# A change to a kernel

A Trainium2 kernel in Tile for eight cores. Each change is traced through the code before it is run; then its result is given, and at the end why.

## The inputs

From the reference program:

~~~python
kernel_name = 'mk_xattn_seq_d1_seqx_r2_5494d4'
~~~

The reference program's inputs, by name, type and shape, before any split over the cores:

~~~text
x: bfloat16 [8, 512, 512]
ctx_1024: bfloat16 [8, 120, 512]
L0_xattn_Wq: bfloat16 [512, 512]
L0_xattn_Wkv: bfloat16 [1024, 512]
L0_xattn_Wo: bfloat16 [512, 512]
L0_xattn_bo: bfloat16 [512]
L0_xattn_ln_q_g: bfloat16 [512]
L0_xattn_ln_q_b: bfloat16 [512]
L0_xattn_ln_kv_g: bfloat16 [512]
L0_xattn_ln_kv_b: bfloat16 [512]
L0_xattn_W1: bfloat16 [2048, 512]
L0_xattn_b1: bfloat16 [2048]
L0_xattn_W2: bfloat16 [512, 2048]
L0_xattn_b2: bfloat16 [512]
~~~

## The kernel

This version passes the check below.

~~~python
from concourse import mybir, bass
from concourse.libnrt import PhysicalAddress, get_dma_mask_from_physical, logical_to_physical_core_id
BF = mybir.dt.bfloat16
F32 = mybir.dt.float32
ALU = mybir.AluOpType
ACTF = mybir.ActivationFunctionType
AXX = mybir.AxisListType.X
AX = ("core_a", "core_b", "hbm")
D, H, HD, FF, NQ, NK = 512, 16, 32, 2048, 512, 120
EPS = 1e-5
SCALE = HD ** -0.5
def input_shard_spec():
    return {
        "x": (AX, None, None),
        "ctx_1024": (AX, None, None),
        "L0_xattn_Wkv": (AX, None),
        "L0_xattn_Wo": (AX, None),
        "L0_xattn_W1": (AX, None),
        "L0_xattn_W2": (None, AX),
    }
def kernel(tc, ins, outs):
    nc = tc.nc
    out = outs[0]
    W = {k[len("L0_xattn_"):]: v for k, v in ins.items() if k.startswith("L0_xattn_")}
    x_in, c_in = ins["x"], ins["ctx_1024"]
    groups = [list(range(8))]
    ET = mybir.EngineType
    with tc.sbuf_pool(name="sb", bufs=1) as p, tc.psum_pool(name="pS", bufs=3) as pS, \
            tc.psum_pool(name="pT", bufs=2) as pTp, tc.psum_pool(name="pG", bufs=3) as pG:
        def bank(pool, tag, dt=F32):
            return pool.tile([128, 512] if dt == F32 else [128, 1024], dt, name=tag, tag=tag)
        psS = lambda dt=F32: bank(pS, "psS", dt)
        psT = lambda dt=F32: bank(pTp, "psT", dt)
        psG = lambda dt=F32: bank(pG, "psG", dt)
        wq = p.tile([128, 4, 512], BF, name="wq")
        wkv = p.tile([128, 512], BF, name="wkv")
        wo = p.tile([64, 512], BF, name="wo")
        w1 = p.tile([128, 2, 512], BF, name="w1")
        w2 = p.tile([128, 4, 256], BF, name="w2")
        xs = p.tile([128, 4, 512], BF, name="xs")
        cs = p.tile([NK, 512], BF, name="cs")
        pr = [p.tile([8, 128], BF, name=f"pr{i}") for i in range(2)]
        pb = p.tile([16, 128], BF, name="pb")
        bo_b = p.tile([128, 512], BF, name="bo_b")
        b2_b = p.tile([128, 512], BF, name="b2_b")
        ident = p.tile([128, 128], BF, name="ident")
        mhalf = p.tile([128, 5], F32, name="mhalf")
        wkvt = p.tile([128, 4, 128], BF, name="wkvt")
        wot = p.tile([128, 4, 64], BF, name="wot")
        w1t = p.tile([128, 4, 256], BF, name="w1t")
        w2t = p.tile([128, 2, 512], BF, name="w2t")
        WQ = p.tile([128, 4, 4, 128], BF, name="WQ")
        WKV = p.tile([128, 8, 4, 128], BF, name="WKV")
        WO = p.tile([128, 8, 4, 64], BF, name="WO")
        W1 = p.tile([128, 8, 4, 256], BF, name="W1")
        W2 = p.tile([128, 8, 2, 512], BF, name="W2")
        gath = p.tile([128, 4, 8, 512], BF, name="gath")
        st = p.tile([128, 5, 6], F32, name="st")
        mv = p.tile([128, 5, 2], F32, name="mv")
        rs = p.tile([128, 5], F32, name="rs")
        xh = p.tile([128, 4, 512], BF, name="xh")
        ch = p.tile([NK, 512], BF, name="ch")
        prc = p.tile([128, 16], F32, name="prc")
        b1c = p.tile([128, 16], F32, name="b1c")
        xT = p.tile([128, 4, 512], BF, name="xT")
        cT = p.tile([128, 4, NK], BF, name="cT")
        qT = p.tile([128, 4, 512], BF, name="qT")
        kT = p.tile([128, 4, NK], BF, name="kT")
        v = p.tile([NK, 16, 33], BF, name="v")
        xb = p.tile([128, 4, 512], BF, name="xb")
        nmx = p.tile([128, 2, 2, 4, 4], BF, name="nmx")
        pT = p.tile([NK, 2, 16, 256], BF, name="pT")
        o = p.tile([128, 4, 512], BF, name="o")
        oT = p.tile([128, 4, 512], BF, name="oT")
        rden = p.tile([128, 4, 2, 8], F32, name="rden")
        x1 = p.tile([128, 4, 512], BF, name="x1")
        x1b = p.tile([128, 4, 512], BF, name="x1b")
        x1T = p.tile([128, 4, 512], BF, name="x1T")
        hT = p.tile([128, 16, 512], BF, name="hT")
        y = p.tile([128, 4, 512], BF, name="y")
        with tc.collective(replica_groups=groups, sems=10,
                           shared_outs=[t[:] for t in (WKV, WO, W1, W2, gath)]) as cc, \
                tc.manual_schedule(engines={ET.PE, ET.Activation, ET.DVE, ET.Pool}):
            wqv = W["Wq"][:, :].rearrange("(t p) c -> p t c", p=128)
            def par(eng, i, nm):
                eng.dma_start(out=pr[i // 2][4 * (i % 2):4 * (i % 2) + 4, :], in_=W[nm][:].rearrange("(a b) -> a b", b=128))
            nc.scalar.preload_act_table(ACTF.Exp)
            par(nc.gpsimd, 0, "ln_q_g")
            par(nc.gpsimd, 1, "ln_q_b")
            for t in range(2):
                nc.sync.dma_start(out=xs[:, t], in_=x_in[0, t * 128:(t + 1) * 128, :])
            nc.sync.dma_start(out=wkv[:], in_=W["Wkv"][:, :])
            nc.sync.dma_start(out=wq[:, 0:2], in_=wqv[:, 0:2])
            nc.sync.dma_start(out=cs[:], in_=c_in[0])
            nc.sync.dma_start(out=wq[:, 2:4], in_=wqv[:, 2:4])
            par(nc.sync, 2, "ln_kv_g")
            par(nc.sync, 3, "ln_kv_b")
            for t in range(2, 4):
                nc.sync.dma_start(out=xs[:, t], in_=x_in[0, t * 128:(t + 1) * 128, :])
            nc.gpsimd.memset(ident[:], 0.0)
            nc.gpsimd.affine_select(out=ident[:], in_=ident[:], compare_op=ALU.not_equal, fill=1.0, base=0,
                                    pattern=[[-1, 128]], channel_multiplier=1)
            nc.gpsimd.memset(mhalf[:], -0.5)
            nc.gpsimd.memset(v[:, :, 32:33], 1.0)
            def bcast(i, dst, src):
                inc = cc.remote_dma_broadcast_einops(
                    dst[:].rearrange("p r a b -> p r (a b)"), src[:].rearrange("p a b -> p (a b)"),
                    remote_sem=cc.sems[i], repeat="R p f -> S p R f")
                return lambda: cc.wait_inc(cc.sems[i], inc, acquire=[dst[:]])
            def stats(i, src, n):
                nc.vector.bn_stats(st[:n, i], src)
                nc.vector.bn_aggr(mv[:n, i], st[:n, i])
            def rstd(lo, hi, n):
                nc.gpsimd.tensor_scalar(rs[:n, lo:hi], mv[:n, lo:hi, 1], EPS, None, ALU.add)
                nc.gpsimd.tensor_tensor(rs[:n, lo:hi], rs[:n, lo:hi], mhalf[:n, lo:hi], ALU.pow)
            def norm(i, dst, src, n):
                nc.vector.tensor_scalar(dst, src, mv[:n, i, 0:1], rs[:n, i:i + 1], ALU.subtract, ALU.mult)
            def affine(eng, dst, src, g, b):
                if eng == "a":
                    nc.scalar.activation(dst, src, ACTF.Identity, bias=prc[:, b:b + 1], scale=prc[:, g:g + 1])
                else:
                    nc.vector.tensor_scalar(dst, src, prc[:, g:g + 1], prc[:, b:b + 1], ALU.mult, ALU.add)
            ps = psG(BF)
            for k in range(4):
                nc.tensor.transpose(ps[:, k * 128:(k + 1) * 128], wkv[:, k * 128:(k + 1) * 128], ident[:])
            nc.scalar.copy(wkvt[:].rearrange("p a b -> p (a b)"), ps[:, :512])
            def par_columns(i):
                ps = psT(BF)
                nc.tensor.transpose(ps[:, :8], pr[i][:], ident[:8, :8])
                nc.scalar.copy(prc[:, 8 * i:8 * i + 8], ps[:, :8])
            stats(0, xs[:, 0], 128)
            rstd(0, 1, 128)
            stats(1, xs[:, 1], 128)
            rstd(1, 2, 128)
            norm(0, xh[:, 0], xs[:, 0], 128)
            norm(1, xh[:, 1], xs[:, 1], 128)
            wait_kv = bcast(0, WKV, wkvt)
            stats(4, cs[:], NK)
            nc.gpsimd.dma_start(out=wo[:], in_=W["Wo"][:, :])
            nc.gpsimd.dma_start(out=w1[:], in_=W["W1"][:, :].rearrange("(t p) c -> p t c", p=128))
            rstd(4, 5, NK)
            nc.gpsimd.dma_start(out=w2[:], in_=W["W2"][:, :].rearrange("(t p) c -> p t c", p=128))
            nc.gpsimd.dma_start(out=pb[:], in_=W["b1"][:].rearrange("(a b) -> a b", b=128))
            def x_transposes(hf, pool, between):
                tl = [pool(BF) for _ in range(2)]
                for t in range(2):
                    if t:
                        between()
                    for k in range(4):
                        c0 = (k % 2) * 256 + t * 128
                        nc.tensor.transpose(tl[k // 2][:, c0:c0 + 128], xh[:, 2 * hf + t, k * 128:(k + 1) * 128], ident[:])
                return tl
            def x_evacuate(hf, tl, engs):
                for k in (0, 2, 1, 3):
                    affine(engs[k // 2], xT[:, k, hf * 256:(hf + 1) * 256], tl[k // 2][:, (k % 2) * 256:(k % 2 + 1) * 256],
                           k, 4 + k)
            def wq_transposes(m2, pool):
                ps = pool(BF)
                for mm in range(2):
                    for k in range(4):
                        nc.tensor.transpose(ps[:, (mm * 4 + k) * 128:(mm * 4 + k + 1) * 128],
                                            wq[:, 2 * m2 + mm, k * 128:(k + 1) * 128], ident[:])
                return WQ[:, 2 * m2:2 * m2 + 2], ps[:].rearrange("p (m k o) -> p m k o", m=2, k=4)
            dst, src = wq_transposes(0, psS)
            nc.scalar.copy(dst, src)
            tx = x_transposes(0, psS, lambda: par_columns(0))
            dst, src = wq_transposes(1, psG)
            x_evacuate(0, tx, "av")
            par_columns(1)
            norm(4, ch[:], cs[:], NK)
            nc.vector.tensor_copy(dst, src)
            def queries(hf, m2, eng, between=None):
                ps = psG()
                qs = slice(hf * 256, (hf + 1) * 256)
                for mm in range(2):
                    for k in (2, 3, 0, 1):
                        nc.tensor.matmul(ps[:, mm * 256:(mm + 1) * 256], lhsT=WQ[:, 2 * m2 + mm, k], rhs=xT[:, k, qs],
                                         start=k == 2, stop=k == 1)
                    if between and mm == 0:
                        between()
                dst, src = qT[:, 2 * m2:2 * m2 + 2, qs], ps[:].rearrange("p (m q) -> p m q", m=2)
                if eng == "a":
                    nc.scalar.mul(dst, src, SCALE)
                else:
                    nc.vector.tensor_scalar(dst, src, SCALE, None, ALU.mult)
            def keys(m2):
                ps = psT()
                for mm in range(2):
                    for k in range(4):
                        nc.tensor.matmul(ps[:, mm * 128:mm * 128 + NK], lhsT=WKV[:, 2 * m2 + mm, k], rhs=cT[:, k],
                                         start=k == 0, stop=k == 3)
                nc.scalar.copy(kT[:, 2 * m2:2 * m2 + 2], ps[:, :256].rearrange("p (m n) -> p m n", m=2)[:, :, :NK])
            def vals():
                ps = psG()
                for k in range(4):
                    nc.tensor.matmul(ps[:NK, :], lhsT=cT[:, k], rhs=WKV[:, 4:8, k], start=k == 0, stop=k == 3)
                nc.scalar.copy(v[:, :, :32], ps[:NK, :].rearrange("p (h d) -> p h d", h=16))
            def shard_wo():
                ps = psG(BF)
                for k in range(4):
                    nc.tensor.transpose(ps[:, k * 64:(k + 1) * 64], wo[:, k * 128:(k + 1) * 128], ident[:64, :64])
                nc.scalar.copy(wot[:].rearrange("p a b -> p (a b)"), ps[:, :256])
                return bcast(1, WO, wot)
            def shard_w1():
                ps = psG(BF)
                for k in range(4):
                    for t in range(2):
                        nc.tensor.transpose(ps[:, k * 256 + t * 128:k * 256 + (t + 1) * 128],
                                            w1[:, t, k * 128:(k + 1) * 128], ident[:])
                nc.scalar.copy(w1t[:].rearrange("p a b -> p (a b)"), ps[:])
                return bcast(2, W1, w1t)
            def shard_w2():
                ps = psG(BF)
                for f in range(2):
                    for t in range(4):
                        nc.tensor.transpose(ps[:, f * 512 + t * 128:f * 512 + (t + 1) * 128],
                                            w2[:, t, f * 128:(f + 1) * 128], ident[:])
                nc.vector.tensor_copy(w2t[:].rearrange("p a b -> p (a b)"), ps[:])
                return bcast(3, W2, w2t)
            def context():
                tl = [psT(BF), psG(BF)]
                for k in range(4):
                    nc.tensor.transpose(tl[k // 2][:, (k % 2) * 128:(k % 2) * 128 + NK], ch[:, k * 128:(k + 1) * 128],
                                        ident[:NK, :NK])
                for k in (0, 2, 1, 3):
                    affine("av"[k // 2], cT[:, k], tl[k // 2][:, (k % 2) * 128:(k % 2) * 128 + NK], 8 + k, 12 + k)
            queries(0, 0, "a", context)
            queries(0, 1, "a")
            stats(2, xs[:, 2], 128)
            rstd(2, 3, 128)
            stats(3, xs[:, 3], 128)
            rstd(3, 4, 128)
            wait_kv()
            keys(0)
            wait_o = shard_wo()
            wait_1 = shard_w1()
            nc.gpsimd.dma_start(out=bo_b[:], in_=W["bo"][:].partition_broadcast(128))
            nc.gpsimd.dma_start(out=b2_b[:], in_=W["b2"][:].partition_broadcast(128))
            pairs = [(hf, mp, jp) for hf in range(2) for mp in range(2) for jp in range(2)]
            def scores(i):
                hf, mp, jp = pairs[i]
                tl = [psS().rearrange("p (m t n) -> p m t n", m=2, t=2) for _ in range(2)]
                for mm in range(2):
                    for t in range(2):
                        q0 = hf * 256 + t * 128
                        for jj in range(2):
                            j = 2 * jp + jj
                            r = slice(32 * j, 32 * j + 32)
                            nc.tensor.matmul(tl[jj][:, mm, t, :NK], lhsT=qT[r, 2 * mp + mm, q0:q0 + 128],
                                             rhs=kT[r, 2 * mp + mm], start=True, stop=True)
                for jj in range(2):
                    nc.vector.tensor_reduce(nmx[:, hf, mp, 2 * jp + jj], tl[jj][:, :, :, :NK], axis=AXX, op=ALU.max,
                                            negate=True)
            def weights(i):
                hf, mp, jp = pairs[i]
                tl = [psT().rearrange("p (m q) -> p m q", m=2) for _ in range(2)]
                for mm in range(2):
                    for jj in range(2):
                        j = 2 * jp + jj
                        r = slice(32 * j, 32 * j + 32)
                        nc.tensor.matmul(tl[jj][:NK, mm], lhsT=kT[r, 2 * mp + mm],
                                         rhs=qT[r, 2 * mp + mm, hf * 256:(hf + 1) * 256], start=mm == 0, stop=False)
                for jj in range(2):
                    j = 2 * jp + jj
                    for c in range(4):
                        nc.tensor.matmul(tl[jj][:NK, c // 2, (c % 2) * 128:(c % 2 + 1) * 128],
                                         lhsT=nmx[:, hf, mp, j, c:c + 1].to_broadcast([128, NK]), rhs=ident[:],
                                         start=False, stop=c == 3)
                    h = 8 * mp + j
                    nc.scalar.activation(pT[:, hf, h:h + 5:4], tl[jj][:NK], ACTF.Exp)
            def values(hf, mp, pool=psG):
                pvs = []
                for t in range(2):
                    ps = pool()
                    pv = ps[:, :264].rearrange("p (h d) -> p h d", h=8)
                    pvs.append(pv)
                    for i in range(8):
                        nc.tensor.matmul(pv[:, i], lhsT=pT[:, hf, 8 * mp + i, t * 128:(t + 1) * 128], rhs=v[:, 8 * mp + i],
                                         start=True, stop=True)
                for t in range(2):
                    nc.vector.reciprocal(rden[:, 2 * hf + t, mp], pvs[t][:, :, 32])
                for t in range(2):
                    tt = 2 * hf + t
                    nc.vector.tensor_tensor(o[:, tt, mp * 256:(mp + 1) * 256].rearrange("p (h d) -> p h d", h=8),
                                            pvs[t][:, :, :32], rden[:, tt, mp].unsqueeze(2).to_broadcast([128, 8, 32]),
                                            ALU.mult)
            def o_transpose(t):
                pt = psG(BF)
                for k in range(4):
                    nc.tensor.transpose(pt[:, k * 128:(k + 1) * 128], o[:, t, k * 128:(k + 1) * 128], ident[:])
                nc.scalar.copy(oT[:, :, t * 128:(t + 1) * 128], pt[:, :512].rearrange("p (k q) -> p k q", k=4))
            def project(t):
                ps = psG()
                for m in range(4):
                    nc.tensor.matmul(ps[:], lhsT=oT[:, m, t * 128:(t + 1) * 128], rhs=WO[:, :, m], start=m == 0, stop=m == 3)
                nc.vector.tensor_tensor(x1[:, t], ps[:], xb[:, t], ALU.add)
                nc.gpsimd.tensor_tensor(x1b[:, t], x1[:, t], b2_b[:], ALU.add)
            def x1_transpose(t, eng):
                pt = psG(BF)
                for k in range(4):
                    nc.tensor.transpose(pt[:, k * 128:(k + 1) * 128], x1[:, t, k * 128:(k + 1) * 128], ident[:])
                dst, src = x1T[:, :, t * 128:(t + 1) * 128], pt[:, :512].rearrange("p (k q) -> p k q", k=4)
                if eng == "a":
                    nc.scalar.copy(dst, src)
                else:
                    nc.vector.tensor_copy(dst, src)
            norm(2, xh[:, 2], xs[:, 2], 128)
            scores(0)
            norm(3, xh[:, 3], xs[:, 3], 128)
            keys(1)
            def second():
                scores(1)
                weights(0)
            x_evacuate(1, x_transposes(1, psG, second), "av")
            for t in range(4):
                nc.gpsimd.tensor_tensor(xb[:, t], xs[:, t], bo_b[:], ALU.add)
            vals()
            scores(2)
            weights(1)
            queries(1, 0, "a")
            scores(3)
            weights(2)
            wait_2 = shard_w2()
            ps = psG(BF)
            nc.tensor.transpose(ps[:, :16], pb[:], ident[:16, :16])
            nc.scalar.copy(b1c[:], ps[:, :16])
            values(0, 0)
            scores(4)
            weights(3)
            queries(1, 1, "a")
            scores(5)
            weights(4)
            values(0, 1)
            scores(6)
            weights(5)
            o_transpose(0)
            o_transpose(1)
            scores(7)
            weights(6)
            wait_o()
            project(0)
            project(1)
            x1_transpose(0, "v")
            weights(7)
            nc.scalar.preload_act_table(ACTF.Silu)
            x1_transpose(1, "v")
            values(1, 0, psS)
            def ffn1(qs, f2):
                w = qs.stop - qs.start
                ps = psS()
                for ff in range(2):
                    for k in range(4):
                        nc.tensor.matmul(ps[:, ff * 256:ff * 256 + w], lhsT=W1[:, f2, k, ff * 128:(ff + 1) * 128],
                                         rhs=x1T[:, k, qs], start=k == 0, stop=k == 3)
                for ff in range(2):
                    f = 2 * f2 + ff
                    nc.scalar.activation(hT[:, f, qs], ps[:, ff * 256:ff * 256 + w], ACTF.Silu, bias=b1c[:, f:f + 1])
            def send(t, cols, parts):
                for arm in tc.SwitchCoreId([ET.Pool, ET.SP], n=512):
                    r = arm.logical % 8
                    base = arm.logical - r
                    phys = lambda k: logical_to_physical_core_id(base + k, arm.node_id_4)
                    me = arm.pa
                    rows = slice(t * 128, (t + 1) * 128)
                    if r == 0:
                        nc.sync.dma_start(out=out[0, rows, cols], in_=y[:, t, cols])
                    for i, lo, hi in parts:
                        sem = cc.sems[4 + i]
                        if lo <= r < hi:
                            tp = PhysicalAddress.from_phys(phys(0), arm.node_id_4)
                            cc.remote_dma(gath[:, t, r, cols], y[:, t, cols], remote_sem=sem, pid=tp.pnc,
                                          routing_id=tp.rid, dma_engine_mask=get_dma_mask_from_physical(me.phys, tp.phys))
                        elif r == 0:
                            n = sum(bin(get_dma_mask_from_physical(phys(k), me.phys)).count("1") for k in range(lo, hi))
                            cc.wait_inc(sem, n, acquire=[gath[:, t, lo:hi, cols]])
                            nc.sync.dma_start(out=out[lo:hi, rows, cols].rearrange("b p c -> p b c"),
                                              in_=gath[:, t, lo:hi, cols])
            def ffn2(t, cols, parts):
                ps = psT()
                w = cols.stop - cols.start
                for f in range(16):
                    nc.tensor.matmul(ps[:, :w], lhsT=hT[:, f, t * 128:(t + 1) * 128], rhs=W2[:, f // 2, f % 2, cols],
                                     start=f == 0, stop=f == 15)
                nc.vector.tensor_tensor(y[:, t, cols], ps[:, :w], x1b[:, t, cols], ALU.add)
                send(t, cols, parts)
            wait_1()
            first = slice(0, 256)
            ffn1(first, 0)
            values(1, 1)
            ffn1(first, 1)
            o_transpose(2)
            o_transpose(3)
            ffn1(first, 2)
            project(2)
            ffn1(first, 3)
            project(3)
            ffn1(first, 4)
            x1_transpose(2, "v")
            ffn1(first, 5)
            x1_transpose(3, "v")
            for f2 in range(6, 8):
                ffn1(first, f2)
            wait_2()
            full = slice(0, 512)
            ffn2(0, full, [(0, 1, 8)])
            ffn2(1, full, [(1, 1, 8)])
            for f2 in range(8):
                ffn1(slice(256, 384), f2)
            ffn2(2, full, [(2, 1, 8)])
            for f2 in range(8):
                ffn1(slice(384, 512), f2)
            ffn2(3, slice(0, 256), [(3, 1, 8)])
            ffn2(3, slice(256, 512), [(4, 1, 4), (5, 4, 8)])
~~~

## The check

Each version is built for the chip and then run in the instruction-level simulator with its race detector on. The run must end, and the outputs must be finite and agree with the reference within bounds. A version can fail by a data race, a semaphore race, a deadlock, NaN or inf, wrong values, a read of memory that it has not written, or a refusal by the build. The simulator fills memory that was never written with NaN and refuses most reads of bytes that still belong to an earlier tile. Tile gives a tile its slot at its first write; tiles of one tag take their slots in the order in which the code first writes them, while other ready work may be reordered; a deadlock over slots is found when the kernel is built. The race detector takes semaphore waits and drains, with what follows from them, as order. Queue order serves between TensorE's matmuls and transposes, except in the row-tile case below; on another engine it does not order a compute instruction's write after an earlier compute instruction's read, whatever the distance. It also counts as data races, when nothing orders them, two engines on one PSUM bank and 32-partition quadrant, reads included; two matmuls from different row tiles of one tiling mode into one bank and quadrant; and two Pool instructions in which different Q7 cores both read or both write the same 16 partitions, the cores being counted from each operand's start partition. A wait on an engine's compute instruction covers its earlier compute instructions. Most reads of SBUF or PSUM bytes last written under another tensor's name are refused, padding included.

## Change 1, to the kernel above

~~~diff
--- before.py
+++ after.py
@@ -68,7 +68,9 @@
         kT = p.tile([128, 4, NK], BF, name="kT")
         v = p.tile([NK, 16, 33], BF, name="v")
         xb = p.tile([128, 4, 512], BF, name="xb")
-        nmx = p.tile([128, 2, 2, 4, 4], BF, name="nmx")
+        nmx = p.tile([128, 8, 4, 32], BF, name="nmx")
+        nmT = p.tile([128, 8, 128], BF, name="nmT")
+        pick = p.tile([128, 4], BF, name="pick")
         pT = p.tile([NK, 2, 16, 256], BF, name="pT")
         o = p.tile([128, 4, 512], BF, name="o")
         oT = p.tile([128, 4, 512], BF, name="oT")
@@ -100,6 +102,7 @@
             nc.gpsimd.memset(ident[:], 0.0)
             nc.gpsimd.affine_select(out=ident[:], in_=ident[:], compare_op=ALU.not_equal, fill=1.0, base=0,
                                     pattern=[[-1, 128]], channel_multiplier=1)
+            nc.vector.memset(nmx[:], 0.0)
             nc.gpsimd.memset(mhalf[:], -0.5)
             nc.gpsimd.memset(v[:, :, 32:33], 1.0)
             def bcast(i, dst, src):
@@ -139,6 +142,7 @@
             nc.gpsimd.dma_start(out=wo[:], in_=W["Wo"][:, :])
             nc.gpsimd.dma_start(out=w1[:], in_=W["W1"][:, :].rearrange("(t p) c -> p t c", p=128))
             rstd(4, 5, NK)
+            nc.gpsimd.dma_start(out=bo_b[:], in_=W["bo"][:].partition_broadcast(128))
             nc.gpsimd.dma_start(out=w2[:], in_=W["W2"][:, :].rearrange("(t p) c -> p t c", p=128))
             nc.gpsimd.dma_start(out=pb[:], in_=W["b1"][:].rearrange("(a b) -> a b", b=128))
             def x_transposes(hf, pool, between):
@@ -169,16 +173,20 @@
             par_columns(1)
             norm(4, ch[:], cs[:], NK)
             nc.vector.tensor_copy(dst, src)
-            def queries(hf, m2, eng, between=None):
+            def queries(hf, m2, eng, between=None, half=None):
                 ps = psG()
                 qs = slice(hf * 256, (hf + 1) * 256)
                 for mm in range(2):
+                    if half is not None and mm != half:
+                        continue
                     for k in (2, 3, 0, 1):
                         nc.tensor.matmul(ps[:, mm * 256:(mm + 1) * 256], lhsT=WQ[:, 2 * m2 + mm, k], rhs=xT[:, k, qs],
                                          start=k == 2, stop=k == 1)
                     if between and mm == 0:
                         between()
                 dst, src = qT[:, 2 * m2:2 * m2 + 2, qs], ps[:].rearrange("p (m q) -> p m q", m=2)
+                if half is not None:
+                    dst, src = dst[:, half], src[:, half]
                 if eng == "a":
                     nc.scalar.mul(dst, src, SCALE)
                 else:
@@ -190,9 +198,11 @@
                         nc.tensor.matmul(ps[:, mm * 128:mm * 128 + NK], lhsT=WKV[:, 2 * m2 + mm, k], rhs=cT[:, k],
                                          start=k == 0, stop=k == 3)
                 nc.scalar.copy(kT[:, 2 * m2:2 * m2 + 2], ps[:, :256].rearrange("p (m n) -> p m n", m=2)[:, :, :NK])
-            def vals():
+            def vals(between):
                 ps = psG()
                 for k in range(4):
+                    if k == 2:
+                        between()
                     nc.tensor.matmul(ps[:NK, :], lhsT=cT[:, k], rhs=WKV[:, 4:8, k], start=k == 0, stop=k == 3)
                 nc.scalar.copy(v[:, :, :32], ps[:NK, :].rearrange("p (h d) -> p h d", h=16))
             def shard_wo():
@@ -226,6 +236,7 @@
                     affine("av"[k // 2], cT[:, k], tl[k // 2][:, (k % 2) * 128:(k % 2) * 128 + NK], 8 + k, 12 + k)
             queries(0, 0, "a", context)
             queries(0, 1, "a")
+            nc.vector.tensor_reduce(pick[:], ident[:].rearrange("p (j c) -> p c j", j=4)[:, :4, :], axis=AXX, op=ALU.max)
             stats(2, xs[:, 2], 128)
             rstd(2, 3, 128)
             stats(3, xs[:, 3], 128)
@@ -234,8 +245,6 @@
             keys(0)
             wait_o = shard_wo()
             wait_1 = shard_w1()
-            nc.gpsimd.dma_start(out=bo_b[:], in_=W["bo"][:].partition_broadcast(128))
-            nc.gpsimd.dma_start(out=b2_b[:], in_=W["b2"][:].partition_broadcast(128))
             pairs = [(hf, mp, jp) for hf in range(2) for mp in range(2) for jp in range(2)]
             def scores(i):
                 hf, mp, jp = pairs[i]
@@ -249,7 +258,7 @@
                             nc.tensor.matmul(tl[jj][:, mm, t, :NK], lhsT=qT[r, 2 * mp + mm, q0:q0 + 128],
                                              rhs=kT[r, 2 * mp + mm], start=True, stop=True)
                 for jj in range(2):
-                    nc.vector.tensor_reduce(nmx[:, hf, mp, 2 * jp + jj], tl[jj][:, :, :, :NK], axis=AXX, op=ALU.max,
+                    nc.vector.tensor_reduce(nmx[:, i, 2 * jp + jj, :4], tl[jj][:, :, :, :NK], axis=AXX, op=ALU.max,
                                             negate=True)
             def weights(i):
                 hf, mp, jp = pairs[i]
@@ -260,14 +269,22 @@
                         r = slice(32 * j, 32 * j + 32)
                         nc.tensor.matmul(tl[jj][:NK, mm], lhsT=kT[r, 2 * mp + mm],
                                          rhs=qT[r, 2 * mp + mm, hf * 256:(hf + 1) * 256], start=mm == 0, stop=False)
+                for c in range(4):
+                    for jj in range(2):
+                        j = 2 * jp + jj
+                        r = slice(32 * j, 32 * j + 32)
+                        nc.tensor.matmul(tl[jj][:NK, c // 2, (c % 2) * 128:(c % 2 + 1) * 128],
+                                         lhsT=pick[r, c:c + 1].to_broadcast([32, NK]), rhs=nmT[r, i],
+                                         start=False, stop=c == 3)
                 for jj in range(2):
-                    j = 2 * jp + jj
-                    for c in range(4):
-                        nc.tensor.matmul(tl[jj][:NK, c // 2, (c % 2) * 128:(c % 2 + 1) * 128],
-                                         lhsT=nmx[:, hf, mp, j, c:c + 1].to_broadcast([128, NK]), rhs=ident[:],
-                                         start=False, stop=c == 3)
-                    h = 8 * mp + j
+                    h = 8 * mp + 2 * jp + jj
                     nc.scalar.activation(pT[:, hf, h:h + 5:4], tl[jj][:NK], ACTF.Exp)
+            def maxima(i, pool=psG):
+                jp = pairs[i][2]
+                r = slice(64 * jp, 64 * jp + 64)
+                ps = pool(BF)
+                nc.tensor.transpose(ps[:, :128], nmx[:, i].rearrange("p j c -> p (j c)"), ident[:])
+                nc.scalar.copy(nmT[r, i], ps[r, :128])
             def values(hf, mp, pool=psG):
                 pvs = []
                 for t in range(2):
@@ -294,7 +311,6 @@
                 for m in range(4):
                     nc.tensor.matmul(ps[:], lhsT=oT[:, m, t * 128:(t + 1) * 128], rhs=WO[:, :, m], start=m == 0, stop=m == 3)
                 nc.vector.tensor_tensor(x1[:, t], ps[:], xb[:, t], ALU.add)
-                nc.gpsimd.tensor_tensor(x1b[:, t], x1[:, t], b2_b[:], ALU.add)
             def x1_transpose(t, eng):
                 pt = psG(BF)
                 for k in range(4):
@@ -304,47 +320,60 @@
                     nc.scalar.copy(dst, src)
                 else:
                     nc.vector.tensor_copy(dst, src)
+            def residual(t):
+                nc.gpsimd.tensor_tensor(xb[:, t], xs[:, t], bo_b[:], ALU.add)
             norm(2, xh[:, 2], xs[:, 2], 128)
             scores(0)
             norm(3, xh[:, 3], xs[:, 3], 128)
-            keys(1)
+            residual(0)
             def second():
+                keys(1)
                 scores(1)
+                vals(lambda: maxima(0, psT))
                 weights(0)
             x_evacuate(1, x_transposes(1, psG, second), "av")
-            for t in range(4):
-                nc.gpsimd.tensor_tensor(xb[:, t], xs[:, t], bo_b[:], ALU.add)
-            vals()
+            residual(1)
+            wait_2 = shard_w2()
+            maxima(1)
             scores(2)
             weights(1)
             queries(1, 0, "a")
+            maxima(2)
             scores(3)
             weights(2)
-            wait_2 = shard_w2()
             ps = psG(BF)
             nc.tensor.transpose(ps[:, :16], pb[:], ident[:16, :16])
             nc.scalar.copy(b1c[:], ps[:, :16])
             values(0, 0)
+            queries(1, 1, "a", half=0)
+            maxima(3)
             scores(4)
             weights(3)
-            queries(1, 1, "a")
+            queries(1, 1, "a", half=1)
+            maxima(4)
             scores(5)
             weights(4)
             values(0, 1)
+            maxima(5)
             scores(6)
             weights(5)
             o_transpose(0)
             o_transpose(1)
+            maxima(6)
             scores(7)
             weights(6)
+            nc.gpsimd.dma_start(out=b2_b[:], in_=W["b2"][:].partition_broadcast(128))
             wait_o()
             project(0)
+            maxima(7)
             project(1)
             x1_transpose(0, "v")
             weights(7)
             nc.scalar.preload_act_table(ACTF.Silu)
             x1_transpose(1, "v")
             values(1, 0, psS)
+            residual(2)
+            residual(3)
             def ffn1(qs, f2):
                 w = qs.stop - qs.start
                 ps = psS()
@@ -383,10 +412,14 @@
                                      start=f == 0, stop=f == 15)
                 nc.vector.tensor_tensor(y[:, t, cols], ps[:, :w], x1b[:, t, cols], ALU.add)
                 send(t, cols, parts)
+            def bias2(t):
+                nc.gpsimd.tensor_tensor(x1b[:, t], x1[:, t], b2_b[:], ALU.add)
             wait_1()
             first = slice(0, 256)
             ffn1(first, 0)
             values(1, 1)
+            bias2(0)
+            bias2(1)
             ffn1(first, 1)
             o_transpose(2)
             o_transpose(3)
@@ -394,6 +427,8 @@
             project(2)
             ffn1(first, 3)
             project(3)
+            bias2(2)
+            bias2(3)
             ffn1(first, 4)
             x1_transpose(2, "v")
             ffn1(first, 5)
~~~

### Trace

1. The hunks in order.
- `nmx` becomes [128, 8, 4, 32]; `nmT` [128, 8, 128] and `pick` [128, 4] are new, all bf16 SBUF.
- A DVE memset of `nmx` is added; the `bo_b` load moves up the gpsimd queue.
- `queries` gains `half`, selecting one `mm` and one 256-column half of its psG tile.
- `vals` gains `between`, called before `k == 2`.
- DVE builds `pick` from `ident`; the old `bo_b`/`b2_b` loads go.
- `scores` writes `nmx[:, i, 2 * jp + jj, :4]`.
- `weights` replaces K=128 max matmuls by K=32 ones on `pick[r]` and `nmT[r, i]`.
- `maxima(i)` is new: transpose into psG or psT, then an ACT copy to 64 rows of `nmT`.
- The `x1b` add leaves `project` for `bias2`; the `xb` adds become `residual`.
- `keys(1)` moves into `second`; `vals` and `shard_w2` move earlier; `queries(1, 1)` is split; the `b2_b` load moves later.

2. Do the new values equal the old? `scores(i)` reduces [128, 2, 2, 120] to four numbers, so column 32j+c of `nmx[:, i]` holds the negated maximum for c = 2·mm+t. The transpose puts it at partition 32j+c. For i=0, jp=0, `r = slice(64 * jp, 64 * jp + 64)` copies rows 0..63 (j=0,1); for i=7, jp=1, rows 64..127 (j=2,3). `pick` reads `ident[p, 32*j + c]` over j, so pick[p, c] is 1 exactly when p mod 32 = c. The matmul over rows 32j..32j+31 therefore gives nmT[32j+c, q] on every one of the 120 output partitions, in columns `c // 2`, `(c % 2) * 128`. Those are the old targets. The bf16 rounding is the old one too, since the transpose moves it uncast.

3. Is anything unwritten read? The transpose for pair i reads all 128 columns of `nmx[:, i]`, of which `scores` writes 8. `nc.vector.memset(nmx[:], 0.0)` writes the rest, ahead of every reduce on DVE. Only half of `nmT[:, i]` is ever written. `weights(i)` reads `nmT[r, i]` with j = 2jp or 2jp+1, which for jp=1 is rows 64..95 and 96..127: inside the copied 64. The unused rows within each 32 are zeros, so 0·0 adds nothing. `pick` is complete: four columns on 128 partitions, after `ident`'s `affine_select`, whose order Tile derives from the access.

4. Does each `maxima(i)` precede `weights(i)` and follow `scores(i)`? i=0: `scores(0)`, then `vals(lambda: maxima(0, psT))`, then `weights(0)`. i=1: `scores(1)` in `second`, then `maxima(1)`, `scores(2)`, `weights(1)`. i=4: `scores(4)`, `weights(3)`, `maxima(4)`, `scores(5)`, `weights(4)`. i=7: `scores(7)`, `project(0)`, `maxima(7)`, `weights(7)`. All are in code order, and Tile puts semaphores on these dependencies.

5. Can different row tiles meet in one bank? In `weights`, `tl[jj]` gets the score matmuls from row tile 32j and now the pick matmuls from the same `r`. For jp=1: `tl[0]` takes only rows 64..95, `tl[1]` only 96..127. The interleaved `for c` / `for jj` loop alternates banks, never the row tile within one. The Trainium skill's PSUM page counts different row tiles in one bank and quadrant as a collision; here each bank has one row tile. The next pair reuses the slot after the Exp has read it, and the Exp waits on the matmuls.

6. Accumulation flags: `start=mm == 0` clears the bank's bits over the four quadrants that 120 partitions touch; mm=1 overwrites cleared columns and sets their bits; all eight pick writes per pair, four per bank, then add onto set bits. Nothing else starts a group in those banks meanwhile. `vals` holds an open group in a psG bank while `maxima(0, psT)` transposes into a psT bank; a transpose clears bits, but of its own bank only. The accumulation of `vals` survives.

7. Slots, with PE in code order. Entering `second`, `x_transposes` holds two psG tiles (k=0 and k=2 write both at t=0). `vals` takes the third, which needs `shard_w1`'s or an earlier tile evacuated; `nc.scalar.copy(w1t...)` was issued before. In psT (2 slots): `keys(1)`, `maxima(0)`, then `weights(0)`'s pair. The pair waits for `nc.scalar.copy(kT...)` and `nc.scalar.copy(nmT[r, i]...)`, both earlier on ACT and fed by earlier PE work. Inside `vals` the ACT order is nmT copy, then v copy; PE does transpose, k=2, k=3. No instruction waits on a later one.

8. Afterwards `shard_w2` and `maxima(1)` need psG slots: one after the v copy, the other after `x_evacuate`'s affines, already issued on ACT and DVE. `values(0, 1)` holds two and `maxima(5)` takes the third. `project(0)`, `maxima(7)`, `project(1)` are evacuated by DVE, ACT, DVE in that order; `maxima(7)` needs only the reduces of `scores(7)`, earlier on DVE. This closes without a cycle.

9. Split queries: `half=0` writes `ps[:, 0:256]` and reads `src[:, 0]`; `half=1` takes a new tile, writes 256:512 and reads `src[:, 1]`. No unwritten half is read. Together they fill `qT[:, 2:4, 256:512]` before `scores(6)`, the first reader (hf=1, mp=1); `scores(4)` and `scores(5)` use mp=0 from `queries(1, 0)`.

10. Moved reads. `keys(1)` precedes `scores(2)`, the first use of kT blocks 2 and 3. `vals` follows `wait_kv()` and precedes `values(0, 0)`. `residual(0)` and `residual(1)` precede `project(0)`; `residual(2)`, `residual(3)` precede `project(2)`. The `bo_b` load precedes all. `b2_b` is loaded before the `bias2` calls; `bias2(0..3)` follow their projects and come before `ffn2(0)`. Pool operands there are SBUF only, all starting at partition 0, so each Q7 core keeps its own partitions.

11. Could Pool stall a collective? The `residual(0)` add ahead of `shard_w2`'s broadcast needs only `xs` and `bo_b`, both local loads. The `b2_b` load sits before `wait_o()`, whose broadcast was made at `shard_wo`. Semaphore numbers and increments are unchanged; what engine the broadcast uses is not printed.

12. Legality: start partitions 64 and 96 match existing use of `kT[r]`; transpose output and input are bf16; ACT reads `ps[64:128]` into the same partitions; the stationary broadcast is [32, 120]. The max reduce to bf16 sums nothing. Growth is about 4 KiB over roughly 184,000 bytes, under 208 KiB.

13. Forecast: no fault was found. The riskiest access is the K=32 pick matmul adding into the scores bank; `r = slice(32 * j, 32 * j + 32)` keeps it on the row tile of the matmuls before it, and `nmT[r, i]` is filled by the 64-row copy. The version is expected to pass.

Verdict before the run: it passes the check (chance of passing: 87 in 100).

### Result

The version passed the check.

## Why change 1 passed

A near version deadlocked:

~~~text
concourse.bass_interp.DeadlockException: Deadlock detected!
Tile psG_361 (needed by I-362, InstMatmult from kernel.py::286) is waiting for a slot of tag 'psG' (without tag= or offset=, a tile's tag is its name) of pool 'pG' (bufs=3); all of that tag's slots are held by psG_330, psG_331, psG_358.
If the tiles on a line above must be live at the same time, raise bufs= for their tag or give some of them another tag.
Core 0, ins I-363, InstTensorCopy from kernel.py::287 deadlocked waiting for instruction I-362, InstMatmult from kernel.py::286 to complete in instruction I-363
[cut]
~~~

From that version to this one:

~~~diff
--- before.py
+++ after.py
@@ -280,8 +280,8 @@
                     h = 8 * mp + 2 * jp + jj
                     nc.scalar.activation(pT[:, hf, h:h + 5:4], tl[jj][:NK], ACTF.Exp)
-            def maxima(i):
+            def maxima(i, pool=psG):
                 jp = pairs[i][2]
                 r = slice(64 * jp, 64 * jp + 64)
-                ps = psG(BF)
+                ps = pool(BF)
                 nc.tensor.transpose(ps[:, :128], nmx[:, i].rearrange("p j c -> p (j c)"), ident[:])
                 nc.scalar.copy(nmT[r, i], ps[r, :128])
@@ -330,5 +330,5 @@
                 keys(1)
                 scores(1)
-                vals(lambda: maxima(0))
+                vals(lambda: maxima(0, psT))
                 weights(0)
             x_evacuate(1, x_transposes(1, psG, second), "av")
~~~

The tightest place is `vals(lambda: maxima(0, psT))` inside `second`. At that point two psG tiles from `x_transposes(1, psG, second)` are live: they are filled further, at t=1, only after `second` returns, and `x_evacuate` reads them later still. The accumulator of `vals` is the third and last psG slot, open between `k == 1` and `k == 2`. A transpose output requested there from psG can never get a slot, because the holders are released only after PE work that follows it in queue order.

The near version did exactly that: `vals(lambda: maxima(0))` with `ps = psG(BF)`. Its message says a psG tile needed by a matmul instruction waits while `psG_330, psG_331, psG_358` hold all three slots (bufs=3); likely these are the two x tiles and the accumulator. The dependent `InstTensorCopy` is likely the nmT copy.

Here `ps = pool(BF)` with `psT` moves that tile to a tag with two slots. `keys(1)` used one, freed by `nc.scalar.copy(kT...)`, and nothing in `second` holds psT across the call.

On a chip. No chip run of this version is shown, and a pass in the simulator leaves that open.

The trace in hindsight. Step 7 decided it: it counted two psG tiles held, `vals` as the third, and `maxima(0)` in psT. Its detail "k=0 and k=2 write both at t=0" is true; the stated slot source, "`shard_w1`'s or an earlier tile evacuated", is too loose: the two x tiles hold two of the three slots, so `shard_w1`'s tile and those before it must all be evacuated. Step 6's count "all eight pick writes per pair, four per bank, then add onto set bits" recounts correctly as 4 c × 2 jj, so it stands. Step 11 left open what engine the broadcast uses; the pass settles that no deadlock arose in this run, nothing more.

To carry over. When a helper that takes a PSUM tile is called while other tiles of its tag are still open, count the live tiles of that tag against `bufs` at that call, including those whose remaining writes come later on the same in-order engine.
